# A change to a kernel

A Trainium2 kernel in Tile. Each change is traced through the code before it is run; then its result is given, and at the end why.

## The inputs

From the reference program:

~~~python
kernel_name = 'mk_adj_resnorm_d2_adj_512_ad221b'
def setup_inputs(seed: int = 0):
    np.random.seed(seed)
    _w = jnp.asarray
    def _rec_inputs():
        import jax
        import jax.numpy as jnp
        _gk = jax.random.key(seed)
        x = -0.0003929 + 0.9999 * jax.random.normal(jax.random.fold_in(_gk, 1), (64, 256, 512), jnp.float32)
        _w = (1.0 + jnp.arange(256, dtype=jnp.float32)) ** -0.5
        _w = _w / _w.mean()
        _pij = jnp.clip(0.125 * _w[:, None] * _w[None, :], 0.0, 1.0)
        _a = jax.random.uniform(jax.random.fold_in(_gk, 2), (64, 256, 256)) < _pij
        _a = jnp.logical_or(_a, jnp.swapaxes(_a, -1, -2))
        _a = jnp.logical_or(_a, jnp.eye(256, dtype=bool))
        _af = _a.astype(jnp.float32)
        _af = _af * jax.random.uniform(jax.random.fold_in(_gk, 3), (64, 256, 256), jnp.float32, 0.05, 1)
        adj = _af
        _nm = jnp.ones((64, 256), dtype=bool)
        nodemask = jnp.where(_nm, 1.0, 0.0).astype(jnp.float32)
        return x, adj, nodemask
    x, adj, nodemask = _rec_inputs()
    def _L0_gnn_setup():
        import jax, jax.numpy as jnp
        import numpy as np
        B, N, F_IN, F_HID, F_OUT = (32, 1024, 512, 512, 512)
        def _gcn_layer(x, adj, W, b):
            support = jnp.einsum('bnf,fh->bnh', x, W)
            return jnp.einsum('bnm,bmh->bnh', adj, support) + b
        key = jax.random.key(seed)
        ks = jax.random.split(key, 8)
        def xavier(k, fan_in, fan_out):
            bound = float(np.sqrt(6.0 / (fan_in + fan_out)))
            return jax.random.uniform(k, (fan_in, fan_out), jnp.float32, -bound, bound)
        return {'batch_graph': jax.random.normal(ks[0], (B, N, F_IN), jnp.float32), 'adj': jax.random.uniform(ks[1], (B, N, N), jnp.float32), 'W1': xavier(ks[2], F_IN, F_HID), 'b1': jnp.zeros((F_HID,), jnp.float32), 'W2': xavier(ks[3], F_HID, F_HID), 'b2': jnp.zeros((F_HID,), jnp.float32), 'W3': xavier(ks[4], F_HID, F_OUT), 'b3': jnp.zeros((F_OUT,), jnp.float32)}
    _L0_gnn_all = _L0_gnn_setup()
    _L0_gnn_in = {k: v for k, v in _L0_gnn_all.items() if k in ('W1', 'b1', 'W2', 'b2', 'W3', 'b3', )}
    del _L0_gnn_all
    def _L1_gnn_setup():
        import jax, jax.numpy as jnp
        import numpy as np
        B, N, IN_DIM, ATT_DIM = (2, 8192, 512, 512)
        key = jax.random.key(seed)
        k1, k2, k3, k4 = jax.random.split(key, 4)
        X = jax.random.normal(k1, (B, N, IN_DIM), dtype=jnp.float32)
        adj = jax.random.uniform(k2, (B, N, N), dtype=jnp.float32)
        mask = jnp.ones((B, N), dtype=jnp.float32)
        Wqk = jax.random.normal(k3, (IN_DIM, 2 * ATT_DIM), dtype=jnp.float32) / np.sqrt(IN_DIM)
        Wv = jax.random.normal(k4, (IN_DIM, IN_DIM), dtype=jnp.float32) / np.sqrt(IN_DIM)
        return {'X': X, 'adj': adj, 'mask': mask, 'Wqk': Wqk, 'Wv': Wv}
    _L1_gnn_all = _L1_gnn_setup()
    _L1_gnn_in = {k: v for k, v in _L1_gnn_all.items() if k in ('Wqk', 'Wv', )}
    del _L1_gnn_all
    return {
        "x": x,
        "adj": adj,
        "nodemask": nodemask,
        "L0_gnn_W1": _L0_gnn_in["W1"],
        "L0_gnn_b1": _L0_gnn_in["b1"],
        "L0_gnn_W2": _L0_gnn_in["W2"],
        "L0_gnn_b2": _L0_gnn_in["b2"],
        "L0_gnn_W3": _L0_gnn_in["W3"],
        "L0_gnn_b3": _L0_gnn_in["b3"],
        "L1_gnn_Wqk": _L1_gnn_in["Wqk"],
        "L1_gnn_Wv": _L1_gnn_in["Wv"],
    }
~~~

## The kernel

This version passes the check below.

~~~python
import math
from contextlib import ExitStack
import concourse.bass as bass
import concourse.tile as tile
from concourse import mybir
from concourse.masks import make_identity
from concourse._compat import with_exitstack
FP = mybir.dt.float32
AF = mybir.ActivationFunctionType
OP = mybir.AluOpType
AX = mybir.AxisListType
P = 128
PAIR = 2
G = PAIR
@with_exitstack
def gcn_then_graph_attention(ctx: ExitStack, tc: tile.TileContext, xT, xN, adjT, mask, W1, b1, W2, b2, W3, b3,
                             WqT, WkT, Wv, out):
    nc = tc.nc
    NPAIR = xT.shape[0]
    N, D = 256, 512
    NH, DC = N // P, D // P
    HD = D // 2
    EPS = 1e-5
    ISCALE = 1.0 / math.sqrt(D)
    KEYS = ("T1", "T2", "T3", "T4")
    const = ctx.enter_context(tc.tile_pool(name="const", bufs=1))
    pool = ctx.enter_context(tc.tile_pool(name="work", bufs=1))
    small = ctx.enter_context(tc.tile_pool(name="small", bufs=4))
    psum = ctx.enter_context(tc.tile_pool(name="psum", bufs=8, space=bass.MemoryType.PSUM))
    def bank(shape=(P, G, N)):
        return psum.tile(list(shape), FP, name="ps", tag="ps")
    def tmp():
        return pool.tile([P, D], FP, name="tmp", bufs=6)
    def add(o, a, b):
        nc.vector.tensor_tensor(o, a, b, op=OP.add)
    def padd(o, a, b, op=OP.add):
        nc.gpsimd.tensor_tensor(o, a, b, op=op)
    def load_xT(i):
        t = pool.tile([P, DC, G, N], FP, name="xT", bufs=1)
        nc.sync.dma_start(t, xT[i].rearrange("p (c g n) -> p c g n", c=DC, g=G))
        return [t[:, :2], t[:, 2:]]
    def load_adj(i):
        t = pool.tile([P, NH, G, N], FP, name="aT", bufs=2)
        nc.sync.dma_start(t, adjT[i].rearrange("p (k g n) -> p k g n", k=NH, g=G))
        return t
    def load_x(i):
        t = pool.tile([P, G, NH, D], FP, name="x", tag="x", bufs=1)
        nc.sync.dma_start(t, xN[i].rearrange("p (g h f) -> p g h f", g=G, h=NH))
        return t
    def b_sums(B, Ts, eng):
        sub = OP.subtract
        eng.tensor_tensor(Ts[0], B[1], B[0], op=sub)
        eng.tensor_tensor(Ts[1], B[3], Ts[0], op=sub)
        eng.tensor_tensor(Ts[2], B[3], B[1], op=sub)
        eng.tensor_tensor(Ts[3], B[2], Ts[1], op=sub)
    def halves(t, w):
        return t[:, :w], t[:, w:]
    def shaped(shape):
        t = tmp()
        return t.rearrange("p (a b) -> p a b", a=shape[1]) if len(shape) == 3 else t
    def seven(mm, shape, c11, c12, c21, c22, plus=None):
        x = bank(shape)
        mm(1, x, True)
        t1 = shaped(shape)
        nc.scalar.copy(t1, x)
        if plus is not None:
            padd(t1, t1, plus[0])
        yield
        v = bank(shape)
        mm(7, v, True)
        yield
        mm(6, x, False)
        u = shaped(shape)
        nc.scalar.copy(u, x)
        yield
        y = bank(shape)
        mm(2, y, True)
        c11(y, t1)
        yield
        mm(5, x, False)
        q = shaped(shape)
        nc.scalar.copy(q, x)
        if plus is not None:
            padd(q, q, plus[2])
            padd(u, u, plus[1])
        c22(v, q)
        yield
        mm(3, x, False)
        c12(x)
        yield
        mm(4, v, False)
        c21(v, u)
        yield
    def load_w(w, n):
        q = []
        for k in range(2):
            for j in range(2):
                if (k, j) == (0, 1):
                    t = tmp().rearrange("p (c f) -> p c f", c=2)
                else:
                    t = const.tile([P, 2, HD], FP, name=f"w{n}_{k}{j}")
                q.append(t)
                nc.sync.dma_start(t, w[k * HD:(k + 1) * HD, j * HD:(j + 1) * HD].rearrange("(c p) f -> p c f", p=P))
        ts = [const.tile([P, 2, HD], FP, name=f"w{n}_{s}") for s in KEYS]
        b_sums(q, ts, nc.vector)
        return {1: q[0], 2: q[2], 3: q[3], 4: ts[3], 5: ts[0], 6: ts[1], 7: ts[2]}
    xTs = load_xT(0)
    wl = [load_w(W1, 1)]
    aT0 = load_adj(0)
    bcol = []
    for n, b in ((1, b1), (2, b2)):
        t = const.tile([P, DC], FP, name=f"b{n}")
        nc.sync.dma_start(t, b)
        bcol.append(t)
    wl.append(load_w(W2, 2))
    wl.append(load_w(W3, 3))
    b3b = const.tile([P, D], FP, name="b3b")
    nc.sync.dma_start(b3b, b3.partition_broadcast(P))
    mask_t = const.tile([P, NH, NPAIR * G], FP, name="mask_t")
    nc.sync.dma_start(mask_t, mask.rearrange("p (h b) -> p h b", h=NH))
    mask_s = const.tile([P, NH, NPAIR * G], FP, name="mask_s")
    nc.vector.tensor_scalar(mask_s, mask_t, ISCALE, None, op0=OP.mult)
    ident = const.tile([P, P], FP, name="ident")
    make_identity(nc, ident)
    eps = const.tile([P, 1], FP, name="eps")
    nc.vector.memset(eps, EPS)
    mv = {}
    def make_m():
        qk = []
        for name, w in (("q", WqT), ("k", WkT)):
            qk.append([])
            for d in range(DC):
                if name == "k":
                    t = pool.tile([P, D], FP, name="wkT", tag="sup", bufs=7)
                elif d % 2 == 0:
                    two = pool.tile([P, 2, D], FP, name="wqT", tag="act", bufs=4)
                    t = two[:, 0]
                else:
                    t = two[:, 1]
                nc.sync.dma_start(t, w[d * P:(d + 1) * P, :])
                qk[-1].append(t)
        m = [pool.tile([P, 2, D], FP, name="m0", tag="v", bufs=2), const.tile([P, 2, D], FP, name="m1")]
        v0 = const.tile([P, 2, D], FP, name="v0")
        nc.sync.dma_start(v0, Wv[:HD].rearrange("(c p) f -> p c f", p=P))
        v1 = const.tile([P, 2, D], FP, name="v1")
        nc.sync.dma_start(v1, Wv[HD:].rearrange("(c p) f -> p c f", p=P))
        yield
        for f in range(DC):
            pt = bank((P, D))
            for d in range(DC):
                for j in range(DC):
                    nc.tensor.matmul(pt[:, j * P:(j + 1) * P], lhsT=qk[0][d][:, f * P:(f + 1) * P],
                                     rhs=qk[1][d][:, j * P:(j + 1) * P], start=(d == 0 and j == 0),
                                     stop=(d == DC - 1), skip_group_check=True)
            nc.scalar.copy(m[f // 2][:, f % 2, :], pt)
            yield
        ts = [const.tile([P, 2, D], FP, name=f"mv_{s}") for s in KEYS]
        b_sums((v0, m[0], v1, m[1]), ts, nc.gpsimd)
        mv.update({1: v0, 2: v1, 3: m[1], 4: ts[3], 5: ts[0], 6: ts[1], 7: ts[2]})
        yield
    def a_sums(blk, shape):
        S = [pool.tile(list(shape), FP, name="S", tag="S", bufs=6) for _ in range(4)]
        sub = OP.subtract
        padd(S[2], blk(0, 0), blk(1, 0), sub)
        padd(S[0], blk(1, 0), blk(1, 1))
        padd(S[1], S[0], blk(0, 0), sub)
        padd(S[3], blk(0, 1), S[1], sub)
        return {1: blk(0, 0), 2: blk(0, 1), 4: blk(1, 1), 5: S[0], 6: S[1], 7: S[2], 3: S[3]}
    def support(hT, w):
        src = a_sums(lambda h, k: hT[k][:, :, :, h * P:(h + 1) * P], (P, 2, G, P))
        C = [[pool.tile([P, G, HD], FP, name="sup", tag="sup", bufs=7) for _ in range(2)] for _ in range(2)]
        def mm(n, ps, first):
            for g in range(G):
                for c in range(2):
                    nc.tensor.matmul(ps[:, g], lhsT=src[n][:, c, g], rhs=w[n][:, c], start=(first and g == 0 and c == 0),
                                     stop=(g == G - 1 and c == 1), skip_group_check=True)
        yield from seven(mm, (P, G, HD), lambda y, t: add(C[0][0], y, t), lambda x: nc.scalar.copy(C[0][1], x),
                         lambda v, t: add(C[1][0], v, t), lambda v, t: add(C[1][1], v, t))
        return C
    def aggregate(C, aT, b):
        hT = [pool.tile([P, 2, G, N], FP, name="hT", tag="act", bufs=4) for _ in range(2)]
        for c in range(DC):
            ps = bank()
            for g in range(G):
                for k in range(NH):
                    nc.tensor.matmul(ps[:, g], lhsT=C[k][c // 2][:, g, (c % 2) * P:(c % 2 + 1) * P],
                                     rhs=aT[:, k, g], start=(g == 0 and k == 0), stop=(g == G - 1 and k == NH - 1),
                                     skip_group_check=True)
            nc.scalar.activation(hT[c // 2][:, c % 2], ps, AF.Relu, bias=b[:, c:c + 1])
            yield
        return hT
    def adj_sums(aT):
        S = pool.tile([P, 4, G, P], FP, name="aS", bufs=1)
        blk = lambda i, k: aT[:, k, :, i * P:(i + 1) * P]
        sub = OP.subtract
        padd(S[:, 0], blk(1, 0), blk(1, 1))
        padd(S[:, 1], S[:, 0], blk(0, 0), sub)
        padd(S[:, 2], blk(0, 0), blk(1, 0), sub)
        padd(S[:, 3], blk(0, 1), S[:, 1], sub)
        return {1: blk(0, 0), 2: blk(0, 1), 4: blk(1, 1), 5: S[:, 0], 6: S[:, 1], 7: S[:, 2], 3: S[:, 3]}
    def adj_times(aS, B, c11, c12, c21, c22, plus=None):
        Ts = [pool.tile([P, G, HD], FP, name="T", tag="T", bufs=4) for _ in range(4)]
        b_sums((B[0][0], B[0][1], B[1][0], B[1][1]), Ts, nc.gpsimd)
        mov = {1: B[0][0], 2: B[1][0], 3: B[1][1], 4: Ts[3], 5: Ts[0], 6: Ts[1], 7: Ts[2]}
        def mm(n, ps, first):
            for g in range(G):
                nc.tensor.matmul(ps[:, g], lhsT=aS[n][:, g], rhs=mov[n][:, g], start=(first and g == 0),
                                 stop=(g == G - 1), skip_group_check=True)
        yield from seven(mm, (P, G, HD), c11, c12, c21, c22, plus=plus)
    def stats(src):
        st = small.tile([P, NH, 6], FP, name="st")
        mvt = small.tile([P, NH, 2], FP, name="mv")
        for h in range(NH):
            nc.vector.bn_stats(st[:, h, :], src[:, h, :])
            nc.vector.bn_aggr(mvt[:, h, :], st[:, h, :])
        sd = small.tile([P, NH], FP, name="sd")
        nc.scalar.activation(sd, mvt[:, :, 1], AF.Sqrt, bias=eps)
        rs = small.tile([P, NH], FP, name="rs")
        nc.vector.reciprocal(rs, sd)
        return mvt, rs
    def layernorm(t):
        mvt, rs = stats(t)
        for h in range(NH):
            nc.vector.tensor_scalar(t[:, h, :], t[:, h, :], mvt[:, h, 0:1], rs[:, h:h + 1],
                                    op0=OP.subtract, op1=OP.mult)
    def softmax_rows(w):
        pw = bank((G, N))
        for h in range(NH):
            nc.tensor.transpose(pw[:, h * P:(h + 1) * P], w[:, h, :], ident)
        nmax = small.tile([G, 1], FP, name="nmax")
        nc.vector.tensor_reduce(nmax, pw, AX.X, OP.max, negate=True)
        e = small.tile([G, N], FP, name="e", bufs=1)
        tot = small.tile([G, 1], FP, name="tot")
        nc.scalar.activation(e, pw, AF.Exp, bias=nmax, accum_out=tot)
        rtot = small.tile([G, 1], FP, name="rtot")
        nc.vector.reciprocal(rtot, tot)
        sm = small.tile([G, N], FP, name="smx", bufs=1)
        nc.vector.tensor_scalar(sm, e, rtot, None, op0=OP.mult)
        return sm
    def softmax_cols(sm):
        ps = bank((P, NH, G))
        for h in range(NH):
            nc.tensor.transpose(ps[:, h, :], sm[:, h * P:(h + 1) * P], ident[:G, :G])
        s = small.tile([P, NH, G], FP, name="s", bufs=2)
        nc.vector.tensor_copy(s, ps)
        return s
    def front(i, hT, aT):
        C = yield from support(hT, wl[0])
        nxt = load_xT(i + 1) if i + 1 < NPAIR else None
        hT = yield from aggregate(C, aT, bcol[0])
        C = yield from support(hT, wl[1])
        hT = yield from aggregate(C, aT, bcol[1])
        return hT, nxt
    def back(i, hT, aT, prev):
        x = load_x(i)
        if prev is not None:
            sm = softmax_rows(prev[2])
        src = support(hT, wl[2])
        for _ in range(3):
            next(src)
            yield
        for g in range(G):
            for h in range(NH):
                padd(x[:, g, h, :], x[:, g, h, :], b3b)
        if prev is not None:
            s = softmax_cols(sm)
            for g in range(G):
                finish(i - 1, g, prev, s)
        C = yield from src
        aS = adj_sums(aT)
        r = pool.tile([P, G, NH, D], FP, name="r", bufs=1)
        xb = lambda h, j: x[:, :, h, j * HD:(j + 1) * HD]
        rb = lambda h, j: r[:, :, h, j * HD:(j + 1) * HD]
        yield from adj_times(aS, C, lambda y, t: add(rb(0, 0), y, t), lambda x: add(rb(0, 1), x, xb(0, 1)),
                             lambda v, t: add(rb(1, 0), v, t), lambda v, t: add(rb(1, 1), v, t),
                             plus=(xb(0, 0), xb(1, 0), xb(1, 1)))
        tr = pool.tile([P, 4, NH, 2, 32, 2, G], FP, name="tr", bufs=1)
        x1T = pool.tile([P, NH, 2, P, 2, G], FP, name="x1T", bufs=1)
        for g in range(G):
            layernorm(r[:, g])
            for h in range(NH):
                for k in range(2):
                    nc.vector.transpose(tr[:, :, h, k, :, :, g].rearrange("p q j c -> p c q j"),
                                        r[:, g, h, k * HD:(k + 1) * HD].rearrange("p (c q j) -> p c q j", c=2, q=4))
        for q in range(4):
            for a in range(4):
                nc.sync.dma_start(x1T[q * 32:(q + 1) * 32, :, :, a * 32:(a + 1) * 32].rearrange("p h k j c g -> p (h k) (j c g)"),
                                  tr[a * 32:(a + 1) * 32, q].rearrange("p h k j c g -> p (h k) (j c g)"))
        yield 8
        xm = pool.tile([P, G, NH, D], FP, name="xm", tag="x", bufs=1)
        for h in range(NH):
            for g in range(G):
                b = i * G + g
                nc.scalar.activation(xm[:, g, h, :], r[:, g, h, :], AF.Copy, scale=mask_t[:, h, b:b + 1])
        xmb = [[xm[:, :, h, j * HD:(j + 1) * HD] for j in range(2)] for h in range(2)]
        src = a_sums(lambda h, k: x1T[:, h, k], (P, P, 2, G))
        gt = pool.tile([P, NH, G, D], FP, name="gt", bufs=1)
        gb = lambda h, j: gt[:, h, :, j * HD:(j + 1) * HD]
        w = small.tile([P, NH, G], FP, name="w", bufs=2)
        vs = [None] * G
        def attention(g):
            b = i * G + g
            v = pool.tile([P, NH, D], FP, name="v", tag="v", bufs=2)
            def mm(n, ps, first):
                for c in range(2):
                    nc.tensor.matmul(ps, lhsT=src[n][:, :, c, g], rhs=mv[n][:, c], start=(first and c == 0),
                                     stop=(c == 1), skip_group_check=True)
            def score(y, h):
                prod = tmp()
                nc.vector.scalar_tensor_tensor(prod, y, mask_s[:, h, b:b + 1], gt[:, h, g, :], op0=OP.mult,
                                               op1=OP.mult, accum_out=w[:, h, g:g + 1])
            def c22(ps, t):
                y = tmp()
                add(y, ps, t)
                score(y, 1)
            vs[g] = v
            yield from seven(mm, (P, D), lambda y, t: add(v[:, 0, :], y, t), lambda x: score(x, 0),
                             lambda ps, t: add(v[:, 1, :], ps, t), c22)
        yield from adj_times(aS, xmb, lambda y, t: add(gb(0, 0), y, t), lambda x: nc.scalar.copy(gb(0, 1), x),
                             lambda v, t: add(gb(1, 0), v, t), lambda v, t: add(gb(1, 1), v, t))
        for g in range(G):
            yield from attention(g)
        return r, vs, w
    def finish(i, g, prev, s):
        r, vs, _ = prev
        for h in range(NH):
            nc.vector.scalar_tensor_tensor(vs[g][:, h, :], vs[g][:, h, :], s[:, h, g:g + 1], r[:, g, h, :],
                                           op0=OP.mult, op1=OP.add)
        layernorm(vs[g])
        nc.sync.dma_start(out[i, :, g * NH * D:(g + 1) * NH * D].rearrange("p (h f) -> p h f", h=NH), vs[g])
    def run(*gens):
        res = [None] * len(gens)
        live = {k: 0 for k in range(len(gens))}
        while live:
            k = min(live, key=live.get)
            try:
                hold = next(gens[k])
                live[k] += 1 + (hold or 0)
            except StopIteration as e:
                res[k] = e.value
                del live[k]
        return res
    aTs = aT0
    state = prev = None
    for i in range(NPAIR + 1):
        gens = []
        if i < NPAIR:
            aT = aT0 if i == 0 else load_adj(i)
            gens.append(front(i, xTs, aT))
        if i == 0:
            gens.append(make_m())
        else:
            gens.append(back(i - 1, state[0], state[1], prev))
        res = run(*gens)
        if i > 0:
            prev = res[-1]
        if i < NPAIR:
            hT, xTs = res[0]
            state = (hT, aT)
    sm = softmax_rows(prev[2])
    s = softmax_cols(sm)
    for g in range(G):
        finish(NPAIR - 1, g, prev, s)
def kernel(**inputs):
    import numpy as np
    import concourse.bacc as bacc
    from concourse.bass_utils import run_bass_kernel_spmd
    a = {k: np.asarray(v) for k, v in inputs.items()}
    B, N, D = a["x"].shape
    NP = B // PAIR
    x6 = a["x"].reshape(NP, PAIR, 2, P, D)
    aj = a["adj"].reshape(NP, PAIR, N, 2, P)
    D2 = a["L1_gnn_Wqk"].shape[1] // 2
    col = lambda b: b.reshape(D // P, P).T
    feeds = {
        "xT": a["x"].reshape(NP, PAIR, N, D // P, P).transpose(0, 4, 3, 1, 2).reshape(NP, P, -1),
        "xN": x6.transpose(0, 3, 1, 2, 4).reshape(NP, P, -1),
        "adjT": aj.transpose(0, 4, 3, 1, 2).reshape(NP, P, -1),
        "mask": a["nodemask"].reshape(B, 2, P).transpose(2, 1, 0).reshape(P, -1),
        "W1": a["L0_gnn_W1"], "b1": col(a["L0_gnn_b1"]), "W2": a["L0_gnn_W2"], "b2": col(a["L0_gnn_b2"]),
        "W3": a["L0_gnn_W3"], "b3": a["L0_gnn_b3"],
        "WqT": a["L1_gnn_Wqk"][:, :D2].T, "WkT": a["L1_gnn_Wqk"][:, D2:].T, "Wv": a["L1_gnn_Wv"],
    }
    nc = bacc.Bacc("TRN2", target_bir_lowering=False, num_devices=1)
    arrays, args = {}, []
    for name, v in feeds.items():
        v = np.ascontiguousarray(v)
        arrays[f"in_{name}"] = v
        args.append(nc.dram_tensor(f"in_{name}", v.shape, mybir.dt.from_np(v.dtype), kind="ExternalInput").ap())
    args.append(nc.dram_tensor("out_0", (NP, P, PAIR * 2 * D), FP, kind="ExternalOutput").ap())
    with tile.TileContext(nc) as tc:
        gcn_then_graph_attention(tc, *args)
    r = run_bass_kernel_spmd(nc, [arrays], core_ids=[0])
    o = r.results[0]["out_0"].reshape(NP, P, PAIR, 2, D)
    return np.ascontiguousarray(o.transpose(0, 2, 3, 1, 4).reshape(B, N, D))
~~~

## The check

Each version is built for the chip and then run in the instruction-level simulator with its race detector on. The run must end, and the outputs must be finite and agree with the reference within bounds. A version can fail by a data race, a semaphore race, a deadlock, NaN or inf, wrong values, a read of memory that it has not written, or a refusal by the build. The simulator fills memory that was never written with NaN and refuses most reads of bytes that still belong to an earlier tile. Tile gives a tile its slot at its first write; tiles of one tag take their slots in the order in which the code first writes them, while other ready work may be reordered; a deadlock over slots is found when the kernel is built.

## Change 1, to the kernel above

~~~diff
--- before.py
+++ after.py
@@ -25,8 +25,11 @@
     KEYS = ("T1", "T2", "T3", "T4")
     const = ctx.enter_context(tc.tile_pool(name="const", bufs=1))
     pool = ctx.enter_context(tc.tile_pool(name="work", bufs=1))
-    small = ctx.enter_context(tc.tile_pool(name="small", bufs=4))
+    small = ctx.enter_context(tc.tile_pool(name="small", bufs=2))
+    dram = ctx.enter_context(tc.tile_pool(name="dram", bufs=2, space=bass.MemoryType.DRAM))
     psum = ctx.enter_context(tc.tile_pool(name="psum", bufs=8, space=bass.MemoryType.PSUM))
+    E = mybir.EngineType
+    ctx.enter_context(tc.manual_schedule(engines={E.PE, E.DVE, E.Activation, E.Pool, E.SP}))
     def bank(shape=(P, G, N)):
         return psum.tile(list(shape), FP, name="ps", tag="ps")
     def tmp():
@@ -49,12 +52,10 @@
         return t
     def b_sums(B, Ts, eng):
         sub = OP.subtract
+        eng.tensor_tensor(Ts[2], B[3], B[1], op=sub)
         eng.tensor_tensor(Ts[0], B[1], B[0], op=sub)
         eng.tensor_tensor(Ts[1], B[3], Ts[0], op=sub)
-        eng.tensor_tensor(Ts[2], B[3], B[1], op=sub)
         eng.tensor_tensor(Ts[3], B[2], Ts[1], op=sub)
-    def halves(t, w):
-        return t[:, :w], t[:, w:]
     def shaped(shape):
         t = tmp()
         return t.rearrange("p (a b) -> p a b", a=shape[1]) if len(shape) == 3 else t
@@ -93,9 +94,9 @@
         yield
     def load_w(w, n):
         q = []
-        for k in range(2):
+        for k in (1, 0):
             for j in range(2):
-                if (k, j) == (0, 1):
+                if (k, j) == (1, 1):
                     t = tmp().rearrange("p (c f) -> p c f", c=2)
                 else:
                     t = const.tile([P, 2, HD], FP, name=f"w{n}_{k}{j}")
@@ -158,16 +159,19 @@
         b_sums((v0, m[0], v1, m[1]), ts, nc.gpsimd)
         mv.update({1: v0, 2: v1, 3: m[1], 4: ts[3], 5: ts[0], 6: ts[1], 7: ts[2]})
         yield
-    def a_sums(blk, shape):
-        S = [pool.tile(list(shape), FP, name="S", tag="S", bufs=6) for _ in range(4)]
+    def a_sums(blk, part=None):
+        S = [pool.tile([P, 2, G, P], FP, name="S", tag="S", bufs=11) for _ in range(4)]
         sub = OP.subtract
-        padd(S[2], blk(0, 0), blk(1, 0), sub)
-        padd(S[0], blk(1, 0), blk(1, 1))
-        padd(S[1], S[0], blk(0, 0), sub)
-        padd(S[3], blk(0, 1), S[1], sub)
-        return {1: blk(0, 0), 2: blk(0, 1), 4: blk(1, 1), 5: S[0], 6: S[1], 7: S[2], 3: S[3]}
-    def support(hT, w):
-        src = a_sums(lambda h, k: hT[k][:, :, :, h * P:(h + 1) * P], (P, 2, G, P))
+        def first():
+            padd(S[2], blk(0, 0), blk(1, 0), sub)
+        def rest(n=3):
+            padd(S[0], blk(1, 0), blk(1, 1))
+            padd(S[1], S[0], blk(0, 0), sub)
+            padd(S[3], blk(0, 1), S[1], sub)
+        return {1: blk(0, 0), 2: blk(0, 1), 4: blk(1, 1), 5: S[0], 6: S[1], 7: S[2], 3: S[3]}, first, rest
+    def lower_first(hT):
+        return lambda h, k: hT[1 - k][:, :, :, h * P:(h + 1) * P]
+    def support(src, w):
         C = [[pool.tile([P, G, HD], FP, name="sup", tag="sup", bufs=7) for _ in range(2)] for _ in range(2)]
         def mm(n, ps, first):
             for g in range(G):
@@ -179,7 +183,8 @@
         return C
     def aggregate(C, aT, b):
         hT = [pool.tile([P, 2, G, N], FP, name="hT", tag="act", bufs=4) for _ in range(2)]
-        for c in range(DC):
+        src, first, rest = a_sums(lower_first(hT))
+        for c in (2, 3, 0, 1):
             ps = bank()
             for g in range(G):
                 for k in range(NH):
@@ -187,8 +192,12 @@
                                      rhs=aT[:, k, g], start=(g == 0 and k == 0), stop=(g == G - 1 and k == NH - 1),
                                      skip_group_check=True)
             nc.scalar.activation(hT[c // 2][:, c % 2], ps, AF.Relu, bias=b[:, c:c + 1])
+            if c == 3:
+                first()
+            if c == 1:
+                rest()
             yield
-        return hT
+        return src
     def adj_sums(aT):
         S = pool.tile([P, 4, G, P], FP, name="aS", bufs=1)
         blk = lambda i, k: aT[:, k, :, i * P:(i + 1) * P]
@@ -198,31 +207,25 @@
         padd(S[:, 2], blk(0, 0), blk(1, 0), sub)
         padd(S[:, 3], blk(0, 1), S[:, 1], sub)
         return {1: blk(0, 0), 2: blk(0, 1), 4: blk(1, 1), 5: S[:, 0], 6: S[:, 1], 7: S[:, 2], 3: S[:, 3]}
-    def adj_times(aS, B, c11, c12, c21, c22, plus=None):
+    def t_sums(B):
         Ts = [pool.tile([P, G, HD], FP, name="T", tag="T", bufs=4) for _ in range(4)]
         b_sums((B[0][0], B[0][1], B[1][0], B[1][1]), Ts, nc.gpsimd)
+        return Ts
+    def adj_times(aS, B, Ts, c11, c12, c21, c22, plus=None):
         mov = {1: B[0][0], 2: B[1][0], 3: B[1][1], 4: Ts[3], 5: Ts[0], 6: Ts[1], 7: Ts[2]}
         def mm(n, ps, first):
             for g in range(G):
                 nc.tensor.matmul(ps[:, g], lhsT=aS[n][:, g], rhs=mov[n][:, g], start=(first and g == 0),
                                  stop=(g == G - 1), skip_group_check=True)
         yield from seven(mm, (P, G, HD), c11, c12, c21, c22, plus=plus)
-    def stats(src):
-        st = small.tile([P, NH, 6], FP, name="st")
-        mvt = small.tile([P, NH, 2], FP, name="mv")
-        for h in range(NH):
-            nc.vector.bn_stats(st[:, h, :], src[:, h, :])
-            nc.vector.bn_aggr(mvt[:, h, :], st[:, h, :])
-        sd = small.tile([P, NH], FP, name="sd")
-        nc.scalar.activation(sd, mvt[:, :, 1], AF.Sqrt, bias=eps)
-        rs = small.tile([P, NH], FP, name="rs")
-        nc.vector.reciprocal(rs, sd)
-        return mvt, rs
-    def layernorm(t):
-        mvt, rs = stats(t)
-        for h in range(NH):
-            nc.vector.tensor_scalar(t[:, h, :], t[:, h, :], mvt[:, h, 0:1], rs[:, h:h + 1],
-                                    op0=OP.subtract, op1=OP.mult)
+    def row_stats(st, src):
+        nc.vector.bn_stats(st, src)
+    def inv_std(mvt):
+        rs = small.tile([P, NH, G], FP, name="rs")
+        nc.vector.tensor_scalar(rs, mvt[:, :, :, 1], EPS, -0.5, op0=OP.add, op1=OP.pow)
+        nb = small.tile([P, NH, G], FP, name="nb")
+        nc.vector.scalar_tensor_tensor(nb, mvt[:, :, :, 0], -1.0, rs, op0=OP.mult, op1=OP.mult)
+        return rs, nb
     def softmax_rows(w):
         pw = bank((G, N))
         for h in range(NH):
@@ -234,9 +237,8 @@
         nc.scalar.activation(e, pw, AF.Exp, bias=nmax, accum_out=tot)
         rtot = small.tile([G, 1], FP, name="rtot")
         nc.vector.reciprocal(rtot, tot)
-        sm = small.tile([G, N], FP, name="smx", bufs=1)
-        nc.vector.tensor_scalar(sm, e, rtot, None, op0=OP.mult)
-        return sm
+        nc.vector.tensor_scalar(e, e, rtot, None, op0=OP.mult)
+        return e
     def softmax_cols(sm):
         ps = bank((P, NH, G))
         for h in range(NH):
@@ -244,57 +246,75 @@
         s = small.tile([P, NH, G], FP, name="s", bufs=2)
         nc.vector.tensor_copy(s, ps)
         return s
-    def front(i, hT, aT):
-        C = yield from support(hT, wl[0])
+    def front(i, hT, src, aT):
+        C = yield from support(src, wl[0])
         nxt = load_xT(i + 1) if i + 1 < NPAIR else None
-        hT = yield from aggregate(C, aT, bcol[0])
-        C = yield from support(hT, wl[1])
-        hT = yield from aggregate(C, aT, bcol[1])
-        return hT, nxt
-    def back(i, hT, aT, prev):
+        src = yield from aggregate(C, aT, bcol[0])
+        C = yield from support(src, wl[1])
+        src = yield from aggregate(C, aT, bcol[1])
         x = load_x(i)
-        if prev is not None:
-            sm = softmax_rows(prev[2])
-        src = support(hT, wl[2])
-        for _ in range(3):
-            next(src)
-            yield
-        for g in range(G):
+        steps = support(src, wl[2])
+        next(steps)
+        yield
+        next(steps)
+        yield
+        aS = adj_sums(aT)
+        next(steps)
+        yield
+        for g in range(G):
+            next(steps)
             for h in range(NH):
                 padd(x[:, g, h, :], x[:, g, h, :], b3b)
-        if prev is not None:
-            s = softmax_cols(sm)
-            for g in range(G):
-                finish(i - 1, g, prev, s)
-        C = yield from src
-        aS = adj_sums(aT)
+            yield
+        nS = None
+        if nxt is not None:
+            nS, first, rest = a_sums(lower_first(nxt))
+            first()
+            rest()
+        C = yield from steps
+        return C, aS, x, nxt, nS
+    def back(i, C, aS, x, aT_next):
+        Ts = t_sums(C)
         r = pool.tile([P, G, NH, D], FP, name="r", bufs=1)
         xb = lambda h, j: x[:, :, h, j * HD:(j + 1) * HD]
         rb = lambda h, j: r[:, :, h, j * HD:(j + 1) * HD]
-        yield from adj_times(aS, C, lambda y, t: add(rb(0, 0), y, t), lambda x: add(rb(0, 1), x, xb(0, 1)),
-                             lambda v, t: add(rb(1, 0), v, t), lambda v, t: add(rb(1, 1), v, t),
+        st = small.tile([P, NH, G, 6], FP, name="st")
+        mvt = small.tile([P, NH, G, 2], FP, name="mvt")
+        def block(o, a, b, h=None):
+            add(o, a, b)
+            if h is not None:
+                for g in range(G):
+                    nc.vector.bn_stats(st[:, h, g], r[:, g, h, :])
+                for g in range(G):
+                    nc.vector.bn_aggr(mvt[:, h, g], st[:, h, g])
+        yield from adj_times(aS, C, Ts, lambda y, t: add(rb(0, 0), y, t), lambda x: block(rb(0, 1), x, xb(0, 1), 0),
+                             lambda v, t: block(rb(1, 0), v, t, 1), lambda v, t: add(rb(1, 1), v, t),
                              plus=(xb(0, 0), xb(1, 0), xb(1, 1)))
-        tr = pool.tile([P, 4, NH, 2, 32, 2, G], FP, name="tr", bufs=1)
-        x1T = pool.tile([P, NH, 2, P, 2, G], FP, name="x1T", bufs=1)
-        for g in range(G):
-            layernorm(r[:, g])
-            for h in range(NH):
-                for k in range(2):
-                    nc.vector.transpose(tr[:, :, h, k, :, :, g].rearrange("p q j c -> p c q j"),
-                                        r[:, g, h, k * HD:(k + 1) * HD].rearrange("p (c q j) -> p c q j", c=2, q=4))
-        for q in range(4):
-            for a in range(4):
-                nc.sync.dma_start(x1T[q * 32:(q + 1) * 32, :, :, a * 32:(a + 1) * 32].rearrange("p h k j c g -> p (h k) (j c g)"),
-                                  tr[a * 32:(a + 1) * 32, q].rearrange("p h k j c g -> p (h k) (j c g)"))
-        yield 8
+        rs, nb = inv_std(mvt)
+        b = i * G
+        mrs = small.tile([P, NH, G], FP, name="mrs")
+        nc.vector.tensor_tensor(mrs, rs, mask_t[:, :, b:b + G], op=OP.mult)
+        mnb = small.tile([P, NH, G], FP, name="mnb")
+        nc.vector.tensor_tensor(mnb, nb, mask_t[:, :, b:b + G], op=OP.mult)
         xm = pool.tile([P, G, NH, D], FP, name="xm", tag="x", bufs=1)
+        tr = pool.tile([P, 4, 32, NH, 2, 2, G], FP, name="tr", tag="gt", bufs=1)
+        x1T = pool.tile([P, P, NH, 2, 2, G], FP, name="x1T", bufs=1)
         for h in range(NH):
             for g in range(G):
-                b = i * G + g
-                nc.scalar.activation(xm[:, g, h, :], r[:, g, h, :], AF.Copy, scale=mask_t[:, h, b:b + 1])
+                nc.scalar.activation(xm[:, g, h, :], r[:, g, h, :], AF.Identity, scale=mrs[:, h, g:g + 1],
+                                     bias=mnb[:, h, g:g + 1])
+                nc.vector.tensor_scalar(r[:, g, h, :], r[:, g, h, :], rs[:, h, g:g + 1], nb[:, h, g:g + 1],
+                                        op0=OP.mult, op1=OP.add)
+                for k in range(2):
+                    nc.vector.transpose(tr[:, :, :, h, k, :, g].rearrange("p q j c -> p c q j"),
+                                        r[:, g, h, k * HD:(k + 1) * HD].rearrange("p (c q j) -> p c q j", c=2, q=4))
+        via = dram.tile([4, P, D], FP, name="via")
+        nc.sync.dma_start(via.rearrange("q p e -> p q e"), tr.rearrange("p q j h k c g -> p q (j h k c g)"))
+        for q in range(4):
+            nc.sync.dma_start(x1T[q * 32:(q + 1) * 32].rearrange("p (a j) h k c g -> p a (j h k c g)", a=4),
+                              via[q].rearrange("(a i) e -> i a e", a=4))
         xmb = [[xm[:, :, h, j * HD:(j + 1) * HD] for j in range(2)] for h in range(2)]
-        src = a_sums(lambda h, k: x1T[:, h, k], (P, P, 2, G))
-        gt = pool.tile([P, NH, G, D], FP, name="gt", bufs=1)
+        gt = pool.tile([P, NH, G, D], FP, name="gt", tag="gt", bufs=1)
         gb = lambda h, j: gt[:, h, :, j * HD:(j + 1) * HD]
         w = small.tile([P, NH, G], FP, name="w", bufs=2)
         vs = [None] * G
@@ -303,64 +323,89 @@
             v = pool.tile([P, NH, D], FP, name="v", tag="v", bufs=2)
             def mm(n, ps, first):
                 for c in range(2):
-                    nc.tensor.matmul(ps, lhsT=src[n][:, :, c, g], rhs=mv[n][:, c], start=(first and c == 0),
+                    nc.tensor.matmul(ps, lhsT=src[n][:, c, g], rhs=mv[n][:, c], start=(first and c == 0),
                                      stop=(c == 1), skip_group_check=True)
             def score(y, h):
-                prod = tmp()
-                nc.vector.scalar_tensor_tensor(prod, y, mask_s[:, h, b:b + 1], gt[:, h, g, :], op0=OP.mult,
+                nc.vector.scalar_tensor_tensor(y, y, mask_s[:, h, b:b + 1], gt[:, h, g, :], op0=OP.mult,
                                                op1=OP.mult, accum_out=w[:, h, g:g + 1])
             def c22(ps, t):
-                y = tmp()
-                add(y, ps, t)
-                score(y, 1)
+                add(t, ps, t)
+                score(t, 1)
             vs[g] = v
             yield from seven(mm, (P, D), lambda y, t: add(v[:, 0, :], y, t), lambda x: score(x, 0),
                              lambda ps, t: add(v[:, 1, :], ps, t), c22)
-        yield from adj_times(aS, xmb, lambda y, t: add(gb(0, 0), y, t), lambda x: nc.scalar.copy(gb(0, 1), x),
+        yield from adj_times(aS, xmb, t_sums(xmb), lambda y, t: add(gb(0, 0), y, t), lambda x: nc.scalar.copy(gb(0, 1), x),
                              lambda v, t: add(gb(1, 0), v, t), lambda v, t: add(gb(1, 1), v, t))
+        src, first, rest = a_sums(lambda h, k: x1T[:, :, h, k].rearrange("p n c g -> p c g n"))
+        first()
+        rest()
         for g in range(G):
             yield from attention(g)
         return r, vs, w
-    def finish(i, g, prev, s):
-        r, vs, _ = prev
-        for h in range(NH):
-            nc.vector.scalar_tensor_tensor(vs[g][:, h, :], vs[g][:, h, :], s[:, h, g:g + 1], r[:, g, h, :],
-                                           op0=OP.mult, op1=OP.add)
-        layernorm(vs[g])
-        nc.sync.dma_start(out[i, :, g * NH * D:(g + 1) * NH * D].rearrange("p (h f) -> p h f", h=NH), vs[g])
-    def run(*gens):
-        res = [None] * len(gens)
-        live = {k: 0 for k in range(len(gens))}
-        while live:
-            k = min(live, key=live.get)
-            try:
-                hold = next(gens[k])
-                live[k] += 1 + (hold or 0)
-            except StopIteration as e:
-                res[k] = e.value
-                del live[k]
+    def finish(i, prev):
+        r, vs, w = prev
+        sm = softmax_rows(w)
+        yield
+        s = softmax_cols(sm)
+        for g in range(G):
+            for h in range(NH):
+                nc.vector.scalar_tensor_tensor(vs[g][:, h, :], vs[g][:, h, :], s[:, h, g:g + 1], r[:, g, h, :],
+                                               op0=OP.mult, op1=OP.add)
+        yield
+        st = small.tile([P, NH, G, 6], FP, name="st")
+        mvt = small.tile([P, NH, G, 2], FP, name="mvt")
+        for g in range(G):
+            for h in range(NH):
+                nc.vector.bn_stats(st[:, h, g], vs[g][:, h, :])
+                yield
+        for g in range(G):
+            for h in range(NH):
+                nc.vector.bn_aggr(mvt[:, h, g], st[:, h, g])
+        rs, nb = inv_std(mvt)
+        yield
+        for g in range(G):
+            for h in range(NH):
+                nc.scalar.activation(vs[g][:, h, :], vs[g][:, h, :], AF.Identity, scale=rs[:, h, g:g + 1],
+                                     bias=nb[:, h, g:g + 1])
+                yield
+            nc.sync.dma_start(out[i, :, g * NH * D:(g + 1) * NH * D].rearrange("p (h f) -> p h f", h=NH), vs[g])
+    ORDER = ("F E F" + " B F" + " B F E" + " B F E" * 5 + " F E" * 3 + " B F E" + " B F E" * 3 + " B F" * 3 +
+             (" B F" * 2 + " B" + " B F" * 3 + " B") * 2)
+    def run(order, **gens):
+        res = {}
+        for k in order + "".join(k for k in "FBE") * 60:
+            if k in gens and k not in res:
+                try:
+                    next(gens[k])
+                except StopIteration as e:
+                    res[k] = e.value
+        assert len(res) == len(gens)
         return res
-    aTs = aT0
     state = prev = None
+    xS, first, rest = a_sums(lower_first(xTs))
+    first()
+    rest()
+    aT_next = aT0
     for i in range(NPAIR + 1):
-        gens = []
+        gens = {}
         if i < NPAIR:
-            aT = aT0 if i == 0 else load_adj(i)
-            gens.append(front(i, xTs, aT))
+            aT = aT_next
+            aT_next = load_adj(i + 1) if i + 1 < NPAIR else None
+            gens["F"] = front(i, xTs, xS, aT)
         if i == 0:
-            gens.append(make_m())
+            gens["B"] = make_m()
         else:
-            gens.append(back(i - 1, state[0], state[1], prev))
-        res = run(*gens)
+            gens["B"] = back(i - 1, *state, None)
+        if prev is not None:
+            gens["E"] = finish(i - 2, prev)
+        res = run(ORDER.replace(" ", "") if i else "FB" * 6, **gens)
         if i > 0:
-            prev = res[-1]
+            prev = res["B"]
         if i < NPAIR:
-            hT, xTs = res[0]
-            state = (hT, aT)
-    sm = softmax_rows(prev[2])
-    s = softmax_cols(sm)
-    for g in range(G):
-        finish(NPAIR - 1, g, prev, s)
+            C, aS, x, xTs, xS = res["F"]
+            state = (C, aS, x)
+    for _ in finish(NPAIR - 1, prev):
+        pass
 def kernel(**inputs):
     import numpy as np
     import concourse.bacc as bacc
~~~

### Trace

1. The hunks, in order.
- `small` goes from 4 to 2 bufs. A DRAM pool `dram` appears. `tc.manual_schedule` covers PE, DVE, Activation, Pool and SP.
- `b_sums` computes `Ts[2]` first, and `load_w` takes row halves in the order (1, 0).
- `a_sums` uses tag `S` with 11 bufs and returns `first` and `rest`. `lower_first` swaps the feature halves. `aggregate` runs c = 2, 3, 0, 1.
- `t_sums` is split out. The statistics become `bn_*` plus a `pow` of -0.5. Softmax is scaled in place in `e`.
- `front` now holds the third support, `adj_sums` and `load_x`.
- `back` makes `tr` share tag `gt` (bufs=1) with `gt`, and moves the transposed data through DRAM tile `via`.
- `finish` is a generator. `ORDER` fixes the interleaving. `load_adj(i + 1)` is issued at the start of trip i.

2. Is the half swap consistent? `hT[1 - k]` makes left block column 0 the upper feature half. `for k in (1, 0)` gives q = W10, W11, W00, W01, the same permutation of rows. Only `q[1]`, the `tmp` tile, is absent from the returned map. The product is unchanged.

3. Does the `via` route give the same `x1T`? `tr` at partition 32a+i holds feature i of block q for row j of row block a. `via[q].rearrange("(a i) e -> i a e", a=4)` sends it to partition 32q+i, column 32a+j. One element run is 32·2·2·2·2 = 512 = D. The indices agree.

4. Space, in bytes per partition. Const: weights 21·2048 = 43008, `b3b` 2048, `m1` 4096, `v0` and `v1` 8192, `mv_*` 16384, `ident` 512, masks 1024, `b1`, `b2` and `eps` 96; total 75360. Work: tmp 12, xT 8, aT 8, x 8, S 22, sup 14, act 16, v 8, aS 4, T 8, r 8, gt 8, x1T 8 KiB, which is 132 KiB = 135168. Small: `e` 1024, `st` 192, ten other names at 64 each, 640; total 1856. The sum is 212384. The Trainium skill's SBUF page leaves about 208 KiB, so only a few hundred bytes remain. It fits.

5. Step counts. `seven` yields 7 times. In `front`, F1-7 is support, F8-11 aggregate, F12-18 support, F19-22 aggregate, F23 `load_x`, F28 the next `S` sums. In `back`, B1-7 is the first adjacency product, B8 the normalisation, `via` and the second product's first step, B8-14 the second product, B15-21 and B22-28 attention.

6. Can tag `x` jam? `load_x` is at F23, and `ORDER` puts F23 after B14, where the last read of `xm` stands. `xm` is first written at B8, after the reads of `x` in B1-6. This closes.

7. Can `r`, `v` or `S` jam? E2 reads the old `r` before B4 writes the new one. The old `v` tiles leave by DMA at E10 and E12, and new ones are first written at B18, later in `ORDER`. `m0` has no reader after `b_sums` in `make_m`. For `S`, the peak is four tiles from B15 plus four from F20-22, 8 of 11; at F28 two remain live and four are added. No shortage appears.

8. Are the new operands legal? `pow` acts on variance plus 1e-5, which is positive. Pool's new calls touch only SBUF. `score(x, 0)` writes `y` in PSUM as fp32, with one PSUM tensor input and `gt` from SBUF. These are within the PSUM page's rules in the Trainium skill.

9. Who holds `aT`? Its pool line is unchanged, `name="aT", bufs=2`. Trip 0 has `aT0` and `load_adj(1)`, filling both slots. Trip 1 starts with `aT_next = load_adj(i + 1)`, pair 2, which needs the slot of `aT0`. Is `aT0` finished by then? `adj_sums` returns `{1: blk(0, 0), 2: blk(0, 1), 4: blk(1, 1), ...}`, which are views of `aT`, and `state = (C, aS, x)` carries them into `back(0, ...)` during trip 1. The second product's `mm(4, v, False)` at B14 reads `blk(1, 1)` of `aT0`. So the pair-2 load waits for B14's matmul.

10. Does anything before B14 need the SP queue behind that load? At B8, `nc.sync.dma_start(via..., tr...)` is issued on SP after `load_adj(2)`. SP keeps the written order under `manual_schedule`, and the DMA page of the Trainium skill says semaphore waits happen on the issuing sequencer before dispatch. The `tr` transfer therefore cannot start while `load_adj(2)` waits.

11. Does B14 depend on that transfer? `tr` and `gt` share one slot. The first write of `gt` is `add(gb(0, 0), y, t)` on DVE at B11, and it needs `tr` released, hence the `via` transfer done. Later on DVE, B12 runs c22, `add(gb(1, 1), v, t)`, which reads bank `v`. B14's `mm(4, v, False)` writes that bank and must follow the read.

12. The loop: `load_adj(2)` on SP waits for B14's matmul on PE; that waits for c22 on DVE at B12, which stands behind the B11 write to `gt`; that waits for the transfer out of `tr`; and that stands behind `load_adj(2)` on SP. Could trip 1 escape? `aT0` and `aT1` both have future readers, because front(1) needs `aT1`, so no third slot exists. A middle trip has the same form. The last loads, in trips 30 and 31, matter no more, since trip 1 already stops. The earlier kernel issued `load_adj(i)` after all readers of `aT(i-2)` had been written, so it lacked this edge.

13. The half swap, layout, space and other tags close. The riskiest finding is the cycle among one SP queue, two `aT` slots and the single `gt` slot. It uses only fixed orders and is met in trip 1 on every schedule, before any output value matters. The forecast is a slot deadlock, found when the kernel is built.

Verdict before the run: it deadlocks (chance of passing: 7 in 100).

### Result

The version deadlocked.

~~~text
DeadlockException: Deadlock detected!
Tile aT_474 (needed by I-475, InstDMACopy from kernel.py::47) is waiting for a slot of tag 'aT' (without tag= or offset=, a tile's tag is its name) of pool 'work' (bufs=2); all of that tag's slots are held by aT_148, aT_89.
Tile gt_650 (needed by I-692, InstTensorTensor from kernel.py::38) is waiting for a slot of tag 'gt' (without tag= or offset=, a tile's tag is its name) of pool 'work' (bufs=1); all of that tag's slots are held by tr_626.
If the tiles on a line above must be live at the same time, raise bufs= for their tag or give some of them another tag.
  line 436, in kernel: with tile.TileContext(nc) as tc:
~~~

## Trying a fix

Steps 9 to 12 found this fault: `aT_474` is the pair-2 load at line 47, its slots held by `aT_148` and `aT_89`; `gt_650`, written by I-692, waits for `tr_626`. The load must be written after B14 reads the older `aT`.

~~~diff
--- before.py
+++ after.py
@@ -274,5 +274,5 @@
         C = yield from steps
         return C, aS, x, nxt, nS
-    def back(i, C, aS, x, aT_next):
+    def back(i, C, aS, x):
         Ts = t_sums(C)
         r = pool.tile([P, G, NH, D], FP, name="r", bufs=1)
@@ -337,4 +337,5 @@
         yield from adj_times(aS, xmb, t_sums(xmb), lambda y, t: add(gb(0, 0), y, t), lambda x: nc.scalar.copy(gb(0, 1), x),
                              lambda v, t: add(gb(1, 0), v, t), lambda v, t: add(gb(1, 1), v, t))
+        aT_next = load_adj(i + 2) if i + 2 < NPAIR else None
         src, first, rest = a_sums(lambda h, k: x1T[:, :, h, k].rearrange("p n c g -> p c g n"))
         first()
@@ -342,5 +343,5 @@
         for g in range(G):
             yield from attention(g)
-        return r, vs, w
+        return (r, vs, w), aT_next
     def finish(i, prev):
         r, vs, w = prev
@@ -391,15 +392,16 @@
         if i < NPAIR:
             aT = aT_next
-            aT_next = load_adj(i + 1) if i + 1 < NPAIR else None
+            if i == 0:
+                aT_next = load_adj(1)
             gens["F"] = front(i, xTs, xS, aT)
         if i == 0:
             gens["B"] = make_m()
         else:
-            gens["B"] = back(i - 1, *state, None)
+            gens["B"] = back(i - 1, *state)
         if prev is not None:
             gens["E"] = finish(i - 2, prev)
         res = run(ORDER.replace(" ", "") if i else "FB" * 6, **gens)
         if i > 0:
-            prev = res["B"]
+            prev, aT_next = res["B"]
         if i < NPAIR:
             C, aS, x, xTs, xS = res["F"]
~~~

At B15 every reader of the older `aT` is already written, and so are the `via` transfers, so the load waits only for earlier work while still running a trip ahead. Counts for `x`, `r`, `sup`, `tmp`, `S` and the PSUM banks stay within their slots in `ORDER`. No space is added, but the margin is only a few hundred bytes, and numerical or race faults of the untested rewrite could still appear. A pass is likely. Chance of passing: 83 in 100.

The patched version was refused by the build.

~~~text
DOES NOT COMPILE: (TensorScalarPtr: I-616)Source Kernel "kernel:"File "kernel.py",line 225 [INTERNAL_ERROR] [NCC_IXCG864] ISA check failed
 6# 0x0000559C89E8259B in bin/walrus_driver
[cut]
~~~

### A second try, on top of the first

The first fault is gone: scheduling finishes, and a refusal it hid now shows. The message names I-616, TensorScalarPtr, line 225, NCC_IXCG864, ISA check failed; its tail is cut, and no field is named. Line 225, counted from the top, is the call in `inv_std` that applies `op0=OP.add, op1=OP.pow` to the variance with immediates `EPS` and -0.5. It is first emitted at B8. The `tensor_scalar` that builds `mask_s`, also with an immediate, stood in the passing kernel; the second operation, `pow`, is new and so the likely offender. Change 1 brought it in for the Sqrt and reciprocal pair. A repair can give (variance + `EPS`) to the power -0.5 without `pow`; the earlier pair does that. Both callers, `back` and `finish`, share `inv_std`, so one place mends both, and `eps` still exists.

~~~diff
--- before.py
+++ after.py
@@ -223,5 +223,6 @@
     def inv_std(mvt):
         rs = small.tile([P, NH, G], FP, name="rs")
-        nc.vector.tensor_scalar(rs, mvt[:, :, :, 1], EPS, -0.5, op0=OP.add, op1=OP.pow)
+        nc.scalar.activation(rs, mvt[:, :, :, 1], AF.Sqrt, bias=eps)
+        nc.vector.reciprocal(rs, rs)
         nb = small.tile([P, NH, G], FP, name="nb")
         nc.vector.scalar_tensor_tensor(nb, mvt[:, :, :, 0], -1.0, rs, op0=OP.mult, op1=OP.mult)
~~~

Both calls have forms that the passing kernel used, and `reciprocal` runs in place, so the spare bytes remain. The new Activation step waits for `bn_aggr` on DVE, written earlier, and DVE's next step waits for it; no cycle arises in written order. The main risk is that the cause rests on an unnamed field, and that line 227, with its immediate -1.0, or another new form is refused next. Chance of passing: 77 in 100.

The patched version passed the check.

The run confirms both patches together; it was not on a chip. They cure both faults: the prefetch stays a trip ahead but starts at B15, and `pow` is given up. "The load must be written after B14 reads the older `aT`" is stricter than the fault asks: written right after the `via` transfer at B8, the load would no longer stand in front of the transfer out of `tr`, and this cycle would be gone. By the same rule the end of a trip would also serve; neither place was run. That `pow` alone was refused was not tested. "Both calls have forms that the passing kernel used" is false: there, `reciprocal(rs, sd)` was not in place, and the tiles had no pair axis.

## Why change 1 failed

The deciding rule is slot release against fixed queue order: the slots come from the code and the message, and the order from `manual_schedule`.

The second fault has another rule: an instruction must also pass the build's instruction check, whatever its operand values. The refusal names the instruction's line but no field, so that the `pow` operation breaks the rule is likely, not shown.

On a chip. The build stops while the instructions are being ordered, so no program exists and nothing reaches a chip.

The trace in hindsight. The forecast of a slot deadlock was right, with the right cause. Steps 9 to 12 decided it and match both lines of the message.

Step 6 is false in "after B14, where the last read of `xm` stands": `mm(4)` moves `Ts[3]`, so the last read is `mm(3)` at B13. F23 comes after B19, so its conclusion holds.

Step 12 is false in "The last loads, in trips 30 and 31": `load_adj(i + 1) if i + 1 < NPAIR` gives the last load in trip 30 and none in trip 31.

Step 8 asked only whether the base of `pow` is positive and passed the line. With the deadlock gone, the build refused that very line, and the patched version passed without it. Step 10 rested on `manual_schedule` keeping written order on SP, whose definition is not printed; the message bears it out. The space sum recounts to 212384.

To carry over. When engine order becomes manual and a prefetch moves ahead of the old tile's last reader, check whether any DMA that this reader depends on, also through a shared tag such as `tr` and `gt`, stands behind the prefetch on the same queue. A deadlock found while the kernel is built says nothing of whether a new operation such as `pow` will be accepted.
